# A change to a kernel

A Trainium2 kernel in raw Bass. Each change is traced through the code before it is run; then its result is given, and at the end why.

## The inputs

From the reference program:

~~~python
kernel_name = 'mk_flamingo_gated_d4_seqx_r4_f0add8'
~~~

The reference program's inputs, by name, type and shape:

~~~text
x: float32 [8, 256, 256]
ctx_768: float32 [8, 77, 192]
mask_BxS_bf1: bool [8, 256]
mask_BxS2_bf1: bool [8, 77]
g_xattn: float32 [4]
g_ffn: float32 [4]
L0_xattn_Wq: float32 [256, 128]
L0_xattn_Wk: float32 [192, 128]
L0_xattn_Wv: float32 [192, 256]
L0_xattn_W_film_in: float32 [256, 512]
L0_xattn_b_film_in: float32 [512]
L0_xattn_W_film_out: float32 [256, 512]
L0_xattn_b_film_out: float32 [512]
L0_xattn_g_norm_in: float32 [256]
L0_xattn_b_norm_in: float32 [256]
L0_xattn_g_norm_out: float32 [256]
L0_xattn_b_norm_out: float32 [256]
L0_xattn_g_ffn: float32 [256]
L0_xattn_b_ffn: float32 [256]
L0_xattn_W1: float32 [256, 1024]
L0_xattn_b1: float32 [1024]
L0_xattn_W2: float32 [1024, 256]
L0_xattn_b2: float32 [256]
L0_xattn_log_dt: float32 [256]
L0_xattn_A_re: float32 [256, 64]
L0_xattn_A_im: float32 [256, 64]
L0_xattn_C_re: float32 [256, 64]
L0_xattn_C_im: float32 [256, 64]
L0_xattn_D_skip: float32 [256]
L0_xattn_mod_gate: float32 []
L0_ffn_w_router: float32 [256, 8]
L0_ffn_w1: float32 [8, 256, 1024]
L0_ffn_b1: float32 [8, 1024]
L0_ffn_w2: float32 [8, 1024, 256]
L0_ffn_b2: float32 [8, 256]
L1_xattn_w_q: float32 [256, 1024]
L1_xattn_w_k: float32 [192, 1024]
L1_xattn_w_v: float32 [192, 1024]
L1_xattn_w_out: float32 [1024, 256]
L1_xattn_b_out: float32 [256]
L1_ffn_W1: float32 [8, 256, 1024]
L1_ffn_b1: float32 [8, 1024]
L1_ffn_W2: float32 [8, 1024, 256]
L1_ffn_b2: float32 [8, 256]
L1_ffn_Wr: float32 [256, 8]
L1_ffn_br: float32 [8]
L2_xattn_Wq: float32 [256, 1024]
L2_xattn_Wk: float32 [192, 1024]
L2_xattn_Wv: float32 [192, 1024]
L2_xattn_Wout: float32 [1024, 256]
L2_xattn_bout: float32 [256]
L2_ffn_router_w: float32 [8, 256]
L2_ffn_gate_w: float32 [8, 704, 256]
L2_ffn_up_w: float32 [8, 704, 256]
L2_ffn_down_w: float32 [8, 256, 704]
L3_xattn_Wq: float32 [256, 512]
L3_xattn_Wk: float32 [192, 512]
L3_xattn_Wv: float32 [192, 512]
L3_xattn_Wo: float32 [512, 256]
L3_xattn_bo: float32 [256]
L3_ffn_Wg: float32 [16, 256]
L3_ffn_We_gate: float32 [16, 128, 256]
L3_ffn_We_up: float32 [16, 128, 256]
L3_ffn_We_down: float32 [16, 256, 128]
L3_ffn_Ws_gate: float32 [512, 256]
L3_ffn_Ws_up: float32 [512, 256]
L3_ffn_Ws_down: float32 [256, 512]
L3_ffn_Wsg: float32 [1, 256]
~~~

## The kernel

This version passes the check below. Parts that the changes do not touch are left out, as marked.

~~~python
import math
from contextlib import ExitStack
import concourse.bass as bass
from concourse import mybir
F32 = mybir.dt.float32
F16 = mybir.dt.float16
U32 = mybir.dt.uint32
U8 = mybir.dt.uint8
ALU = mybir.AluOpType
ACT = mybir.ActivationFunctionType
X = mybir.AxisListType.X
P = 128
B, S, D = 8, 256, 256
NT = B * S // P
KD = D // P
# ... lines 16 to 22 left out
SLOT = 4096
PIECE = 2048
# ... lines 25 to 27 left out
ROUND = 12582912.0
CAPACITY = int(1.5 * B * S * 2 / 8)
TROWS, NTILE = 256, 23
PAIRS, SINGLES = 16, 7
GATHERS = 2 * PAIRS + SINGLES
STEPS3 = 24
# ... lines 34 to 44 left out
J_X0, J_F0, J_X1, J_X2, J_X3, J_SH, J_E3 = 0, 1, 2, 4, 6, 7, 8
def build(nc, a, out):
    ctx = ExitStack()
    with ctx:
# ... lines 49 to 54 left out
        raw = sb("w_raw", [P, 2, PIECE])
# ... lines 56 to 59 left out
        less = sb("less", [P, 8, 8])
        tok1 = sb("token_numbers", [P, NT])
        wsp = sb("w_split", [P, 2, 2, SLOT], F16)
# ... lines 63 to 71 left out
        ident, iota = cst[:, 0:P], cst[:, C_IOTA:C_IOTA + 16]
# ... lines 73 to 88 left out
        ps = ctx.enter_context(nc.psum_tensor("ps", [P, 8, 512], F32))
        kdram = nc.dram_tensor("s4_kernel", [D, KROW, 2], F16, kind="Internal").ap()
        xnd = nc.dram_tensor("normed_rows", [B * S, D], F32, kind="Internal").ap()
        xacc = nc.dram_tensor("residual_rows", [B * S + TROWS, D], F32, kind="Internal").ap()
        wd3 = nc.dram_tensor("split_experts_3", [16, P, 768], F32, kind="Internal").ap()
        ysd = nc.dram_tensor("expert_rows_3", [2 * STEPS3 * P, D], F32, kind="Internal").ap()
        wd = [nc.dram_tensor(f"split_experts_{l}", [8, P, (N1[l] + N2[l]) // 2], F32, kind="Internal").ap() for l in range(3)]
        class Area:
            def __init__(self, at=0):
                self.at = at
            def f32(self, *dims):
                n = math.prod(dims)
                v = arena[:, self.at:self.at + n]
                self.at += n
                assert self.at <= ARENA, self.at
                return shaped(v, dims)
            def f16(self, *dims):
                n = math.prod(dims)
                v = arena[:, self.at:self.at + n // 2].bitcast(F16)
                self.at += n // 2
                assert self.at <= ARENA, self.at
                return shaped(v, dims)
        def shaped(v, dims):
            if len(dims) == 1:
                return v
            names = "abcde"[:len(dims)]
            return v.rearrange(f"p ({' '.join(names)}) -> p {' '.join(names)}",
                               **{n: d for n, d in zip(names, dims)})
# ... lines 117 to 126 left out
        s_w = sem("weights_split")
        s_wfree = sem("weights_used")
# ... lines 129 to 137 left out
        prog = {"pe": [], "act": [], "dve": []}
# ... lines 139 to 146 left out
        def mm3(out_ap, lhs, rhs, start, stop):
            pe.matmul(out_ap, lhs(0), rhs(0), start=start, stop=False)
            pe.matmul(out_ap, lhs(0), rhs(1), start=False, stop=False)
            return pe.matmul(out_ap, lhs(1), rhs(0), start=False, stop=stop)
        def bcast(v, n):
            return v.unsqueeze(1).to_broadcast([v.shape[0], n, v.shape[1]])
        def nothing(*args):
# ... lines 154 to 159 left out
        class Norm:
# ... lines 161 to 165 left out
            def __init__(self, name, src, keep=None, affine=None, reloads=0, route=None):
                self.src, self.keep, self.affine, self.reloads, self.route = src, keep, affine, reloads, route
                self.rs = Norm.stat_runs
                Norm.stat_runs += 1
                self.rt = None
# ... lines 171 to 250 left out
        def norm_stage(n, stage):
# ... lines 252 to 256 left out
            if n.route is None:
                prog["dve"].append(lambda: barrier(dve, 2, stage))
                prog["act"].append(lambda: barrier(act, 1, stage))
# ... lines 260 to 265 stand in the diff
        route_sems = [sem("route_" + n) for n in ("logits_ready", "exp_arg_ready", "exp_ready", "chosen_ready",
                                                  "positions_ready", "tiles_ready", "one_hots_ready",
# ... lines 268 to 274 left out
        class Route:
            def __init__(self, name, layer):
                self.layer = layer
                self.col, self.E = ROUTERS[layer]
# ... lines 279 to 285 stand in the diff
                self.mx = ar.f32(NT, 8)
                self.ix = ar.f32(NT, 8)
# ... lines 288 to 300 left out
                self.wh = ar.f16(2, NT, 2) if layer < 3 else None
                self.row = ar.f32(cols)
                self.pad = ar.f32(cols)
                self.to = ar.f32(cols).bitcast(U32) if layer < 3 else None
# ... lines 305 to 317 stand in the diff
                self.less = less[:] if layer < 3 else ar.f32(16, 16)
                assert ar.at <= (ROUTE3_END if layer == 3 else ROUTE_END), ar.at
                onehot = Area(ONEHOT)
                self.oh_lo = onehot.f16(2 * NT, P)
# ... lines 322 to 324 left out
            def owners(self, at, n, cum):
                nth = iota16[0:1, 0:n].unsqueeze(2).to_broadcast([1, n, self.ne])
                dve.tensor_tensor(self.cmp[0:1, at:at + n], bcast(cum[0:1], n), nth, ALU.is_le)
            def places(self, pos):
                ne = self.ne
                dve.tensor_tensor(self.cp, self.bp, self.np, ALU.add)
                dve.tensor_scalar(self.bq, self.bp, float(PAIRS), None, ALU.min)
                dve.drain()
                dve.tensor_scalar(self.cq, self.cp, float(PAIRS), None, ALU.min)
                dve.scalar_tensor_tensor(self.bs, self.bq, -2.0, self.base, ALU.mult, ALU.add)
# ... lines 335 to 347 stand in the diff
                dve.drain()
                dve.scalar_tensor_tensor(self.pp, self.bq, float(TROWS), self.off, ALU.mult, ALU.subtract)
                dve.tensor_tensor(self.pos2, pos, bcast(self.off, NT), ALU.add)
# ... lines 351 to 355 left out
            def tiles(self):
                layer, den, ne, rows_, ntile, cols = self.layer, self.den, self.ne, self.rows_, self.nt_, self.cols_
                total = ps[:, 5, NT * ne:NT * ne + ne]
# ... lines 359 to 396 stand in the diff
                dve.tensor_reduce(self.slot, self.pr, X, ALU.add)
                dve.drain()
# ... lines 399 to 429 left out
            def lists(self):
                ne, cols = self.ne, self.cols_
                ids, w = ps[:, 6, 0:cols], wgt[:, :, 0:ne].unsqueeze(2).to_broadcast([P, NT, 2, ne])
# ... lines 433 to 465 left out
            def logits(self, t, norm):
                E, c0 = self.E, self.col
# ... lines 468 to 472 left out
            def pe_part(self):
# ... lines 474 to 498 left out
            def act_part(self):
# ... lines 500 to 508 left out
            def dve_part(self):
# ... lines 510 to 570 left out
                dve.wait_ge(self.pos, layer + 1)
# ... lines 572 to 579 left out
        TOK = 512
        NCH = B * S // TOK
        Q = TOK // P
        class Ffn:
            def __init__(self, name, job, pairs, cols, act_fn, up, down, gated, bias1, b2_row,
# ... lines 585 to 604 left out
                else:
                    self.s_up, self.s_act, self.s_upfree = before.s_up, before.s_act, before.s_upfree
                    self.s_hhi, self.s_h, self.s_hfree = before.s_hhi, before.s_h, before.s_hfree
                    self.units = before.units + NCH * before.nh
# ... lines 609 to 635 stand in the diff
                else:
                    with fori(0, self.pairs) as i:
                        steps(2 * i, 0, False, True)
# ... lines 639 to 645 stand in the diff
                        pe.wait_ge(ex.s_w1[off], 8 * i0 + 16 + 16 * ex.loads[off])
                        pe.wait_ge(ex.s_w2[off], 8 * i0 + 16 + 16 * ex.loads[off])
                    else:
                        pe.wait_ge(s_w, self.job + i0 + off + 1)
                def up(off, h, g, k, j):
                    return ex.wu(off, h, g, k, j) if ex else self.up(wsp[:, (self.job + off) % 2, h], g, k, j)
                def down(off, h, m, j):
                    return ex.wd(off, h, m, j) if ex else self.down(wsp[0:m, (self.job + off) % 2, h], j)
                def unit_up(i0, off, c, j):
# ... lines 655 to 657 left out
                    pe.wait_ge(self.s_h, n + 1)
# ... lines 659 to 664 left out
                def unit_down(i0, off, c, j):
# ... lines 666 to 669 left out
                    pe.wait_ge(self.s_h, n + 1 + self.R)
                    first = self.each or j == 0
                    final = self.each or j == self.nh - 1
                    if first:
                        pe.wait_ge(self.s_yfree, (n - self.units if self.each else step) + 1)
                    for q in range(Q):
# ... lines 676 to 682 left out
                        last = mm3(o, lambda h: self.hh[0:m, r, h, q * P:(q + 1) * P],
                                   lambda h: down(off, h, m, j),
                                   first and self.b2_row is None, final)
                    last.then_inc(self.s_hfree, 1)
                def end(i0, off):
# ... lines 688 to 701 stand in the diff
                    act.wait_ge(self.s_up, n + 1)
                    settled(act)
# ... lines 704 to 706 left out
                    to = self.hf[0:m, r, :] if self.gated else ps[0:m, bk, :]
                    act.activation(to, ps[0:m, bk, :], self.fn, scale=INV, **kw)\
                        .then_inc(self.s_act, 1)
                    act.wait_ge(self.s_upfree if self.gated else self.s_act, n + 1 + self.R)
# ... lines 711 to 718 stand in the diff
                    hf = ps[0:m, bk + 1 if self.gated else bk, :]
                    if self.gated:
                        dve.wait_ge(self.s_act, n + 1 + self.R)
                        dve.scalar_tensor_tensor(hf, hf, INV, self.hf[0:m, r, :], ALU.mult, ALU.mult)\
                            .then_inc(self.s_upfree, 1)
                    dve.wait_ge(self.s_hhi, n + 1)
                    dve.tensor_tensor(self.hh[0:m, r, 1, :], hf, self.hh[0:m, r, 0, :], ALU.subtract)\
                        .then_inc(self.s_h, 1)
                def unit_down(i0, off, c, j):
# ... lines 728 to 731 left out
                    dve.wait_ge(self.s_hfree, n + 1 + self.R)
                    for q in range(Q):
# ... lines 734 to 737 left out
                            y = ps[:, 4 + q, 0:D]
# ... lines 739 to 745 stand in the diff
                self.name, self.cols, self.fn, self.gated = name, cols, act_fn, gated
                self.route, self.norm, self.layer = route, route.norm, route.layer
                self.NH = len(cols)
                self.turn_at = self.NH - self.LAG - 3
# ... lines 750 to 761 left out
                if before is None:
                    self.s_in = [sem(name + f"_rows_gathered_{c}") for c in range(2)]
# ... lines 764 to 766 left out
                    self.s_w1 = [sem(name + f"_up_weights_{c}") for c in range(2)]
                    self.s_w2 = [sem(name + f"_down_weights_{c}") for c in range(2)]
# ... lines 769 to 772 left out
                    self.s_hfree = sem(name + "_down_done")
                    self.s_y = credit(name + "_y_copied", 2)
                    self.s_st = [sem(name + f"_rows_added_{c}") for c in range(2)]
# ... lines 776 to 788 left out
                self.s_upfree = sem(name + "_gate_product_done") if gated else None
# ... lines 790 to 811 left out
            def moved(self, t):
                return self.rows0[t % 2] + 16 * sum(len(tile_columns(n)) for n in range(t % 2, t + 1, 2))
            def loaded(self, t):
                return 16 * (t // 2 + self.loads[t % 2] + 1)
            def up_out(self, t, j, g):
                return ps[0:self.cols[j], self.part(t, j), g * TROWS:g * TROWS + self.rows(t)]
            def walk(self, eng):
# ... lines 819 to 823 left out
                for t in range(NTILE):
                    last = t == NTILE - 1
                    for j in range(NH):
                        nx = j + self.LAG
# ... lines 828 to 864 left out
        class SortedPE:
            def __init__(self, F):
                self.F, self.slot_weights = F, F.route.pe_slot_weights
            def turn(self, t):
# ... lines 869 to 877 left out
            def up(self, t, j):
# ... lines 879 to 891 left out
            def down(self, t, j):
# ... lines 893 to 907 left out
        class SortedACT:
            def __init__(self, F):
                self.F, self.slot_weights = F, nothing
            def turn(self, t):
                F, n = self.F, KD * self.F.rows(t)
                act.wait_ge(F.s_tf, F.tiles + t + 1)
                act.activation(F.xe[:, t % 2, 0, 0:n], ps[:, 6 + t % 2, 0:n], ACT.Copy).then_inc(F.s_th, 1)
            def up(self, t, j):
# ... lines 916 to 926 left out
            def down(self, t, j):
                pass
        class SortedDVE:
            def __init__(self, F):
                self.F, self.slot_weights = F, F.route.dve_slot_weights
            def turn(self, t):
                F, k, n = self.F, t % 2, KD * self.F.rows(t)
                dve.wait_ge(F.s_th, F.tiles + t + 1)
                dve.tensor_tensor(F.xe[:, k, 1, 0:n], ps[:, 6 + k, 0:n], F.xe[:, k, 0, 0:n], ALU.subtract).then_inc(F.s_tl, 1)
            def up(self, t, j):
                F, w = self.F, self.F.rows(t)
                n, m, r = F.unit(t, j), F.cols[j], F.part(t, j)
                hf = F.up_out(t, j, 1 if F.gated else 0)
# ... lines 940 to 943 left out
                dve.tensor_tensor(F.hh[0:m, r, 1, 0:w], hf, F.hh[0:m, r, 0, 0:w], ALU.subtract).then_inc(F.s_h, 1)
            def down(self, t, j):
                F, k = self.F, t % 2
                if j == F.NH - 1:
                    dve.wait_ge(F.s_hfree, F.unit(t, j) + 1)
                    dve.wait_ge(F.s_yf, F.tiles + t + 1)
# ... lines 950 to 952 left out
                    m.then_inc(F.s_y, 1)
        class SortedPool:
            def __init__(self, F, pool):
                self.F, self.pool = F, pool
            def run(self, hook):
                F, pool = self.F, self.pool
                pool.wait_ge(F.route.s_ix, F.layer + 1)
# ... lines 960 to 967 left out
            def rows(self, hook):
                F, pool = self.F, self.pool
                for t in range(NTILE):
                    if t >= 2:
                        pool.wait_ge(F.s_tf, F.tiles + t - 1)
                    for q, n in enumerate(tile_columns(t)):
                        pool.indirect_dma_start(F.xin[:, t % 2, q, :], None, xnd,
                                                bass.IndirectOffsetOnAxis(ap=F.route.ids[:, n:n + 1], axis=0))\
                            .then_inc(F.s_in[t % 2], 16)
# ... lines 977 to 982 left out
            def add(self, t):
                F, pool = self.F, self.pool
                k = t % 2
                pool.wait_ge(F.s_y, F.tiles + t + 1 + 2)
                if t == 0:
                    pool.wait_ge(F.route.s_row, F.layer + 1)
                    pool.wait_ge(s_xac, 16 * (F.layer + 2))
                else:
                    pool.wait_ge(F.s_st[1 - k], F.moved(t - 1))
                    pool.memset(spare[:, 62:63], 0.0).then_inc(F.s_yf, 1)
                for q, n in enumerate(tile_columns(t)):
                    pool.indirect_dma_start(xacc, bass.IndirectOffsetOnAxis(ap=F.route.to[:, n:n + 1], axis=0),
                                            F.ysb[:, k, q * D:(q + 1) * D], None, compute_op=ALU.add)\
                        .then_inc(F.s_st[k], 16)
        def stored(sp, step_):
            n = len([p for p in pieces if p.dram is not None and p.number <= STORES[step_]])
# ... lines 999 to 1024 stand in the diff
                    sp.dma_start(xnd[4 * c * P:4 * (c + 1) * P].rearrange("(t p) d -> p t d", p=P),
                                 self.norm.keep[:, 4 * c:4 * c + 4, :]).then_inc(s_xnd, 16)
# ... lines 1027 to 1058 stand in the diff
                    for t in range(4 * c, 4 * c + 4):
# ... lines 1060 to 1134 stand in the diff
                act.wait_ge(self.s_hfree, self.U0 + s_ + 1)
                if s_ >= 2:
# ... lines 1137 to 1169 stand in the diff
            def __init__(self, name, jobq, jobk, inner, dh, layer, merged, before=None):
                self.name, self.jobq, self.jobk = name, jobq, jobk
# ... lines 1172 to 1207 left out
                self.s_tr = before.s_tr if before else [sem(f"probs_transposed{k}") for k in range(2)]
# ... lines 1209 to 1275 left out
            def walk(self, fori, eng):
# ... lines 1277 to 1376 left out
        class AttnPE:
            def __init__(self, A):
                self.A = A
            def event(self, k, b, g, i):
                A = self.A
                T, U = b * A.G + g + i * A.G, b * A.G + g
# ... lines 1383 to 1443 left out
            def __init__(self, A):
                self.A = A
# ... lines 1446 to 1479 left out
            def __init__(self, A):
                self.A = A
# ... lines 1482 to 1532 left out
            def __init__(self, A, sp):
                self.A, self.sp = A, sp
# ... lines 1535 to 1557 left out
            def pe_part():
                for j in sorted({A.jobq, A.jobk}):
                    pe.wait_ge(s_w, j + 1)
                if not A.merged:
                    pe.wait_ge(A.s_z, 1)
                A.walk(pe.Fori, AttnPE(A))
                pe.drain().then_inc(s_wfree, len({A.jobq, A.jobk}))
                barrier(pe, 0, stage)
            def act_part():
                if not A.merged:
                    act.wait_ge(A.s_z, 1)
                A.walk(act.Fori, AttnACT(A))
                barrier(act, 1, stage)
# ... lines 1571 to 1728 left out
            def pe_part(self):
                pe.wait_ge(self.s_t, 1)
                for g in range(D // 8):
                    l = self.e2[:, 8 * g:8 * g + 8, :].rearrange("p d a -> p (d a)")
                    r = self.e1[:, 8 * g:8 * g + 8, :].rearrange("p d a -> p (d a)")
                    m = pe.matmul(ps[:, g // 4, (g % 4) * P:(g % 4 + 1) * P], l, r, start=True, stop=True)
                    if g % 4 == 3:
                        m.then_inc(self.s_k, 1)
# ... lines 1737 to 1794 left out
            def walk(self, fori, step):
                step(-1, False, False, True)
                step(0, False, True, True)
                with fori(0, B - 2) as i:
                    step(i + 1, True, True, True)
                step(B - 1, True, True, False)
                step(B, True, False, False)
            def pe_part(self):
                pe.wait_ge(s_w, J_X0 + 1)
                pe.wait_ge(self.s_z, 1)
                self.walk(pe.Fori, self.pe_step)
# ... lines 1806 to 1855 left out
            def act_part(self):
                act.wait_ge(self.s_z, 1)
                self.walk(act.Fori, self.act_step)
# ... lines 1859 to 1995 left out
        class Conv:
            def __init__(self):
                self.s_t = [sem(f"toeplitz_loaded_{r}") for r in range(TR)]
                self.s_tfree = credit("toeplitz_used", TR)
                self.s_y = sem("conv_full")
                self.s_yfree = credit("conv_bank_free", TR)
            def act_part(self):
# ... lines 2003 to 2009 left out
            def pe_part(self):
# ... lines 2011 to 2027 left out
            def dve_part(self):
# ... lines 2029 to 2036 left out
        s_rows = sem("rows_loaded")
        N_CONST, N_ROWS = 16 * 8, 16
        stage = [0]
        def finish_stage():
            n = stage[0]
            prog["dve"].append(lambda: barrier(dve, 2, n))
            prog["act"].append(lambda: barrier(act, 1, n))
            prog["pe"].append(lambda: barrier(pe, 0, n))
            stage[0] += 1
        def norm(n):
# ... lines 2047 to 2101 left out
        def route(layer):
# ... lines 2103 to 2111 left out
        def experts(F, dense=None):
            def act_part():
                F.walk(SortedACT(F))
                F.added(act)
                for c in range(4):
                    act.dma_start(x[:, 4 * c:4 * c + 4, :], xacc[4 * c * P:4 * (c + 1) * P].rearrange("(t p) d -> p t d", p=P))\
                        .then_inc(s_xr[c], 16)
# ... lines 2119 to 2121 left out
            def pe_dense():
                F.route.pe_slot_weights()
                pe.wait_ge(F.route.s_row, F.layer + 1)
# ... lines 2125 to 2139 left out
        def ffn(f):
            prog["dve"].append(f.dve_part)
            prog["act"].append(f.act_part)
            prog["pe"].append(f.pe_part)
# ... lines 2144 to 2150 left out
        e1 = Sorted("moe1", [P] * 8, ACT.Gelu, False, route(1))
# ... lines 2152 to 2157 left out
        e2 = Sorted("moe2", cols2, ACT.Silu, True, route(2), before=e0)
# ... lines 2159 to 2162 left out
        stage[0] += 1
        r3 = route(3)
# ... lines 2165 to 2176 stand in the diff
                self.src, self.rows, self.n, self.job, self.at = src, rows_, n, job, at
                self.first, self.last, self.dram = first, last, dram
                self.number = len(pieces)
                self.staged = sum(p.dram is not None for p in pieces)
                self.last_of_group = False
                pieces.append(self)
# ... lines 2183 to 2189 left out
        def halves(name):
# ... lines 2191 to 2221 left out
        for F, ps_ in HOOKS.items():
# ... lines 2223 to 2226 left out
        def sp_piece(sp):
            def load(n):
# ... lines 2229 to 2231 left out
                sp.dma_start(raw[0:p.rows, n % 2, 0:p.n], p.src).then_inc(s_raw[n % 2], 16)
            def store(n):
                if n < 0 or pieces[n].dram is None:
                    return
                p = pieces[n]
                sp.wait_ge(s_pc, n + 1)
                sp.dma_start(p.dram.rearrange("p (h n) -> p h n", h=2), stg[:, p.staged % 2, :, 0:p.n].bitcast(F32))\
                    .then_inc(s_sto[p.staged % 2], 16)
# ... lines 2240 to 2294 left out
        def _(sp):
# ... lines 2296 to 2326 left out
            load, store = sp_piece(sp)
# ... lines 2328 to 2438 left out
        return c(np.concatenate(parts, axis=-1))
# ... lines 2440 to 2492 left out
~~~

## The check

Each version is built for the chip and then run in the instruction-level simulator with its race detector on. The run must end, and the outputs must be finite and agree with the reference within bounds. A version can fail by a data race, a semaphore race, a deadlock, NaN or inf, wrong values, a read of memory that it has not written, or a refusal by the build. The simulator fills memory that was never written with NaN and refuses most reads of bytes that still belong to an earlier tile.

## Change 1, to the kernel above

~~~diff
--- before.py
+++ after.py
@@ -260,6 +260,7 @@
                 prog["pe"].append(lambda: barrier(pe, 0, stage))
         ROUTE_END = 3072
         ROUTE3_END = 4608
+        SPARSE_AREA = 4096
         WORK = ROUTE_END
         WSLOT = WORK + 5120
         ONEHOT = WSLOT + 8704
@@ -279,7 +280,7 @@
                 self.full, self.arg, self.ex, self.sel, self.pos, self.s_te, self.s_oh, self.s_tk, self.s_ls, self.s_ix, \
                     self.s_wr, self.s_wl, self.s_row = route_sems
                 ne = self.ne = 16 if layer == 3 else 8
-                self.rows_, self.nt_, self.cols_ = (P, 2 * STEPS3, 2 * STEPS3) if layer == 3 else (P, NTILE, GATHERS)
+                self.rows_, self.nt_, self.cols_ = (P, 2 * PAIRS, 2 * STEPS3) if layer == 3 else (P, NTILE, GATHERS)
                 ntile, cols = self.nt_, self.cols_
                 ar = Area()
                 self.L = ar.f32(NT, 17)
@@ -305,13 +306,13 @@
                 self.from_ = ar.f32(NT, 2).bitcast(U32) if layer == 3 else None
                 self.wsl = ar.f32(cols) if layer < 3 else None
                 self.nt, self.base, self.cum = (ar.f32(ne) for _ in range(3))
-                if layer < 3:
-                    self.np, self.bp, self.cp, self.bq, self.cq, self.bs, self.cs, self.pp, self.over, self.lim, self.off = \
-                        (ar.f32(ne) for _ in range(11))
-                    self.cp88 = ar.f32(ne, ne)
-                    self.inpair = self.pr[:, :, 0, :]
+                self.singles = SINGLES if layer < 3 else PAIRS
+                self.np, self.bp, self.cp, self.bq, self.cq, self.bs, self.cs, self.pp, self.over, self.lim, self.off = \
+                    (ar.f32(ne) for _ in range(11))
+                self.inpair = self.pr[:, :, 0, :]
                 self.c88 = ar.f32(ne, ne)
                 self.cmp = ar.f32(ntile, ne)
+                self.cp88 = shaped(self.cmp.rearrange("p a b -> p (a b)")[:, 0:ne * ne], (ne, ne))
                 self.tef, self.tel = ar.f32(ntile + 1), ar.f32(ntile + 1)
                 self.te = ar.f32(ntile + 1).bitcast(U32)
                 self.ids = ar.f32(cols).bitcast(U32)
@@ -335,13 +336,15 @@
                 dve.drain()
                 dve.scalar_tensor_tensor(self.cs, self.cq, -2.0, self.cum, ALU.mult, ALU.add)
                 dve.tensor_tensor(self.pp, self.cq, self.bq, ALU.subtract)
-                dve.tensor_scalar(self.over, self.bs, SINGLES - 0.5, float(P * (SINGLES + 2)), ALU.is_gt, ALU.mult)
+                if self.singles < PAIRS:
+                    dve.tensor_scalar(self.over, self.bs, SINGLES - 0.5, float(P * (SINGLES + 2)), ALU.is_gt, ALU.mult)
                 dve.tensor_scalar(self.off, self.bs, float(P), float(PAIRS * TROWS), ALU.mult, ALU.add)
                 self.owners(0, PAIRS, self.cq)
                 dve.drain()
                 dve.tensor_scalar(self.lim, self.pp, float(TROWS), None, ALU.mult)
-                dve.tensor_tensor(self.off, self.off, self.over, ALU.subtract)
-                self.owners(PAIRS, SINGLES, self.cs)
+                if self.singles < PAIRS:
+                    dve.tensor_tensor(self.off, self.off, self.over, ALU.subtract)
+                self.owners(PAIRS, self.singles, self.cs)
                 dve.drain()
                 dve.tensor_tensor(self.off, self.off, self.lim, ALU.subtract)
                 dve.tensor_tensor(self.inpair, pos, bcast(self.lim, NT), ALU.is_lt)
@@ -359,38 +362,28 @@
                 pos = ps[:, 5, 0:NT * ne].rearrange("p (t e) -> p t e", t=NT)
                 tef, tel = self.tef[0:1, 0:ntile], self.tel[0:1, 0:ntile]
                 dve.tensor_scalar(self.nt, total, 1.0 / P, (P - 1.0) / P - 0.5 + 0.5 / P, ALU.mult, ALU.add)
-                if layer < 3:
-                    dve.tensor_scalar(self.np, total, 1.0 / TROWS, (P - 1.0) / TROWS - 0.5 + 0.5 / TROWS, ALU.mult, ALU.add)
+                dve.tensor_scalar(self.np, total, 1.0 / TROWS, (P - 1.0) / TROWS - 0.5 + 0.5 / TROWS, ALU.mult, ALU.add)
                 if layer == 1:
                     dve.tensor_reduce(den[:, 1:2], total, X, ALU.add)
                 dve.drain()
                 dve.tensor_scalar(self.nt, self.nt, ROUND, None, ALU.add)
-                if layer < 3:
-                    dve.tensor_scalar(self.np, self.np, ROUND, None, ALU.add)
+                dve.tensor_scalar(self.np, self.np, ROUND, None, ALU.add)
                 if layer == 1:
                     dve.tensor_scalar(den[:, 2:3], den[:, 1:2], 2.0 * B * S + 0.5, None, ALU.is_lt)
                 dve.drain()
                 dve.tensor_scalar(self.nt, self.nt, ROUND, None, ALU.subtract)
-                if layer < 3:
-                    dve.tensor_scalar(self.np, self.np, ROUND, None, ALU.subtract)
+                dve.tensor_scalar(self.np, self.np, ROUND, None, ALU.subtract)
                 if layer == 1:
                     dve.tensor_copy(fits[:, 1:2], den[0:1, 2:3])
                 dve.drain()
                 dve.tensor_tensor(self.c88, bcast(self.nt, ne), self.less, ALU.mult)
-                if layer < 3:
-                    dve.tensor_tensor(self.cp88, bcast(self.np, ne), self.less, ALU.mult)
+                dve.tensor_tensor(self.cp88, bcast(self.np, ne), self.less, ALU.mult)
                 dve.drain()
                 dve.tensor_reduce(self.base, self.c88, X, ALU.add)
-                if layer < 3:
-                    dve.tensor_reduce(self.bp, self.cp88, X, ALU.add)
+                dve.tensor_reduce(self.bp, self.cp88, X, ALU.add)
                 dve.drain()
                 dve.tensor_tensor(self.cum, self.base, self.nt, ALU.add)
-                if layer == 3:
-                    dve.scalar_tensor_tensor(self.pos2, bcast(self.base, NT), float(P), pos, ALU.mult, ALU.add)
-                    dve.drain()
-                    self.owners(0, ntile, self.cum)
-                else:
-                    self.places(pos)
+                self.places(pos)
                 dve.tensor_tensor(self.pr, self.oh, self.pos2.unsqueeze(2).to_broadcast([P, NT, 2, ne]), ALU.mult)
                 dve.drain()
                 dve.tensor_reduce(tef, self.cmp[0:1], X, ALU.add)
@@ -609,27 +602,34 @@
                 self.s_yfree = credit(name + "_y_free", 2 if each else 1)
             def bank(self, j):
                 return 2 * (j % 2) if self.gated else j % 4
-            def schedule(self, fori, unit_up, unit_down, begin, end):
+            def schedule(self, fori, unit_up, unit_down, begin, end, span):
                 nh, lag = self.nh, self.lag
+                c0, c1 = span
+                def middle(i0, off, c):
+                    for j in range(nh):
+                        nx = j + lag
+                        unit_up(i0, off, c, nx) if nx < nh else unit_up(i0, off, c + 1, nx - nh)
+                        unit_down(i0, off, c, j)
                 def steps(i0, off, cont_in, cont_out):
                     if not cont_in:
                         begin(i0, off)
                         for j in range(lag):
-                            unit_up(i0, off, 0, j)
-                    with fori(0, NCH - 1) as c:
-                        for j in range(nh):
-                            nx = j + lag
-                            unit_up(i0, off, c, nx) if nx < nh else unit_up(i0, off, c + 1, nx - nh)
-                            unit_down(i0, off, c, j)
+                            unit_up(i0, off, c0, j)
+                    if c1 - c0 == NCH:
+                        with fori(0, NCH - 1) as c:
+                            middle(i0, off, c)
+                    else:
+                        for c in range(c0, c1 - 1):
+                            middle(i0, off, c)
                     for j in range(nh):
                         nx = j + lag
                         if nx < nh:
-                            unit_up(i0, off, NCH - 1, nx)
+                            unit_up(i0, off, c1 - 1, nx)
                         elif cont_out:
                             if nx == nh:
                                 begin(i0, off + 1)
                             unit_up(i0, off + 1, 0, nx - nh)
-                        unit_down(i0, off, NCH - 1, j)
+                        unit_down(i0, off, c1 - 1, j)
                     end(i0, off)
                 if self.single:
                     steps(0, 0, False, False)
@@ -639,7 +639,7 @@
                         steps(2 * i, 1, True, False)
             def unit(self, i0, off, c, j):
                 return ((i0 + off) * NCH + c) * self.nh + j + self.units
-            def pe_part(self):
+            def pe_part(self, span=(0, NCH)):
                 ex = self.experts
                 def begin(i0, off):
                     if ex:
@@ -688,14 +688,14 @@
                     if ex:
                         pe.drain().then_inc(ex.s_act, ex.NH)
                         pe.drain().then_inc(ex.s_hfree, ex.NH)
-                    else:
+                    elif span[1] == NCH:
                         pe.drain().then_inc(s_wfree, 1)
-                self.schedule(pe.Fori, unit_up, unit_down, begin, end)
+                self.schedule(pe.Fori, unit_up, unit_down, begin, end, span)
                 if ex:
                     for t in range(8, NTILE):
                         begin(t // 2 * 2, t % 2)
                         end(0, 0)
-            def act_part(self):
+            def act_part(self, span=(0, NCH)):
                 def unit_up(i0, off, c, j):
                     n = self.unit(i0, off, c, j)
                     m, r, bk = self.cols[j], j % self.R, self.bank(j)
@@ -711,8 +711,8 @@
                     act.wait_ge(self.s_hfree, n + 1)
                     act.activation(self.hh[0:m, r, 0, :], ps[0:m, bk + 1 if self.gated else bk, :], ACT.Copy)\
                         .then_inc(self.s_hhi, 1)
-                self.schedule(act.Fori, unit_up, nothing, nothing, nothing)
-            def dve_part(self):
+                self.schedule(act.Fori, unit_up, nothing, nothing, nothing, span)
+            def dve_part(self, span=(0, NCH), behind=nothing):
                 def unit_up(i0, off, c, j):
                     n = self.unit(i0, off, c, j)
                     m, r, bk = self.cols[j], j % self.R, self.bank(j)
@@ -739,7 +739,8 @@
                         i = dve.scalar_tensor_tensor(self.dst[:, t, :], y, self.weight(t, i0 + off, j),
                                                      self.dst[:, t, :], ALU.mult, ALU.add)
                     i.then_inc(self.s_yfree, 1)
-                self.schedule(dve.Fori, unit_up, unit_down, nothing, nothing)
+                    behind(c)
+                self.schedule(dve.Fori, unit_up, unit_down, nothing, nothing, span)
         class Sorted:
             R, CR, LAG = 4, 4, 3
             def __init__(self, name, cols, act_fn, gated, route, before=None):
@@ -999,26 +1000,42 @@
             for c in range(2):
                 sp.wait_ge(s_sto[c], 16 * ((n + 1 - c) // 2))
         class Sparse:
-            def __init__(self, route, prev):
-                self.route, self.norm = route, route.norm
+            R, LAG = 4, 2
+            def __init__(self, route, prev, shared):
+                self.route, self.norm, self.shared = route, route.norm, shared
                 at = Area(ROUTE3_END)
                 self.xin = at.f32(2 * STEPS3, D)
                 assert at.at <= ONEHOT
                 self.yv = Area(ROUTE3_END).f32(2, NT, D)
                 ar = Area(ONEHOT)
                 self.xe = ar.f16(2, 2, 2 * 2 * P)
-                self.hh = ar.f16(2, 2, 2 * P)
-                self.hf = ar.f32(2, 2 * P)
+                self.hh = ar.f16(self.R, 2, 2 * P)
+                self.hf = ar.f32(self.R, 2 * P)
                 self.ysb = ar.f32(2, 2, D)
-                self.w = wsp[:].rearrange("p a h n -> p (a h n)")[:, 0:8 * 1536].rearrange("p (s h n) -> p s h n", s=8, h=2)
+                assert ar.at <= ONEHOT + SPARSE_AREA
+                self.halves = [wsp[:, 0].rearrange("p h n -> p (h n)"), raw[:].rearrange("p a n -> p (a n)").bitcast(F16)]
                 self.s_tf, self.s_th, self.s_tl, self.s_up, self.s_act = prev.s_tf, prev.s_th, prev.s_tl, prev.s_up, prev.s_act
                 self.s_upfree, self.s_hhi, self.s_h, self.s_hfree, self.s_y = \
                     prev.s_upfree, prev.s_hhi, prev.s_h, prev.s_hfree, prev.s_y
-                self.s_in, self.s_st = prev.s_in, prev.s_st
+                self.s_rows = prev.s_in + prev.s_st
                 self.s_w = [prev.s_w1[0], prev.s_w2[0], prev.s_w1[1], prev.s_w2[1]]
                 self.rounds = [prev.loads[c] + (NTILE + 1 - c) // 2 for c in range(2)]
                 self.moved = [prev.moved(NTILE - 1), prev.moved(NTILE - 2)]
                 self.T0, self.U0, self.F0 = prev.tiles + NTILE, prev.units + NTILE * prev.NH, NTILE * prev.NH
+                self.loads = [(s_, n) for s_ in range(STEPS3) for n in self.tiles(s_)]
+            def tiles(self, s_):
+                return [PAIRS + s_ // 3 * 2, PAIRS + s_ // 3 * 2 + 1] if s_ % 3 == 2 else [s_ - s_ // 3]
+            def column(self, s_):
+                n = self.tiles(s_)[0]
+                return PAIRS + n if n >= PAIRS else 2 * n
+            def w(self, s_, k):
+                n = self.tiles(s_)
+                i = self.loads.index((s_, n[k % len(n)])) % 8
+                return self.halves[i // 4][:, 1536 * (i % 4):1536 * (i % 4 + 1)].rearrange("p (h n) -> p h n", h=2)
+            def loaded(self, s_):
+                return 16 * (self.rounds[s_ % 4 // 2] + sum(len(self.tiles(n)) for n in range(s_ % 4, s_ + 1, 4)))
+            def stored(self, s_):
+                return 16 * (3 + s_ // 2 + 1)
             def sp_part(self, sp):
                 for c in range(4):
                     sp.wait_ge(self.norm.xn, self.norm.rt + 4 * c + 4)
@@ -1027,32 +1044,35 @@
                 stored(sp, self)
                 sp.wait_ge(s_wfree, J_X3 + 1)
                 sp.wait_ge(self.route.s_te, 4)
-                for t in range(2 * STEPS3):
-                    e = sp.value_load(self.route.te[0:1, t:t + 1], min_val=0, max_val=15)
-                    if t == 5:
-                        sp.wait_ge(s_wfree, J_SH + 1)
-                    if t >= 8:
-                        if t % 2 == 0:
-                            self.store(sp, t // 2 - 4)
-                        sp.wait_ge(self.s_hfree, self.U0 + t // 2 - 3)
-                    sp.dma_start(self.w[:, t % 8].rearrange("p h n -> p (h n)").bitcast(F32),
-                                 wd3[bass.ds(e, 1)].rearrange("e p n -> (e p) n")).then_inc(self.s_w[t // 2 % 4], 16)
-                for s_ in range(STEPS3 - 4, STEPS3):
+                first = 0
+                for i, (s_, n) in enumerate(self.loads):
+                    e = sp.value_load(self.route.te[0:1, n:n + 1], min_val=0, max_val=15)
+                    if i >= 8:
+                        before = self.loads[i - 8][0]
+                        for old in range(first, before):
+                            self.store(sp, old)
+                        first = before
+                        sp.wait_ge(self.s_hfree, self.U0 + before + 1)
+                    sp.dma_start(self.w(s_, n - self.tiles(s_)[0]).rearrange("p h n -> p (h n)").bitcast(F32),
+                                 wd3[bass.ds(e, 1)].rearrange("e p n -> (e p) n")).then_inc(self.s_w[s_ % 4], 16)
+                for s_ in range(first, STEPS3):
                     self.store(sp, s_)
                 for c in range(4):
                     sp.wait_ge(self.s_h, self.U0 + 4 + STEPS3 + c + 1)
                     sp.dma_start(out[:, 4 * c:4 * c + 4, :], x[:, 4 * c:4 * c + 4, :]).then_inc(s_out, 16)
             def store(self, sp, s_):
+                at = self.column(s_) * P
                 sp.wait_ge(self.s_y, self.T0 + 2 + s_ + 1)
-                sp.dma_start(ysd[2 * s_ * P:2 * (s_ + 1) * P].rearrange("(k p) d -> p k d", p=P), self.ysb[:, s_ % 2])\
+                sp.dma_start(ysd[at:at + 2 * P].rearrange("(k p) d -> p k d", p=P), self.ysb[:, s_ % 2])\
                     .then_inc(s_xr[s_ % 2], 16)
             def pool_part(self, pool):
                 pool.wait_ge(self.route.s_ix, 4)
                 pool.wait_ge(s_xnd, 64 * 4)
-                for t in range(2 * STEPS3):
-                    pool.indirect_dma_start(self.xin[:, t, :], None, xnd,
-                                            bass.IndirectOffsetOnAxis(ap=self.route.ids[:, t:t + 1], axis=0))\
-                        .then_inc(self.s_in[t % 2], 16)
+                for s_ in range(STEPS3):
+                    for t in range(self.column(s_), self.column(s_) + 2):
+                        pool.indirect_dma_start(self.xin[:, t, :], None, xnd,
+                                                bass.IndirectOffsetOnAxis(ap=self.route.ids[:, t:t + 1], axis=0))\
+                            .then_inc(self.s_rows[s_ // 6], 16)
                 for r in range(2):
                     pool.wait_ge(s_xr[r], self.stored(STEPS3 - 1))
                 for c in range(4):
@@ -1060,75 +1080,71 @@
                         for j in range(2):
                             pool.indirect_dma_start(self.yv[:, j, t, :], None, ysd,
                                                     bass.IndirectOffsetOnAxis(ap=self.route.from_[:, t, j:j + 1], axis=0))\
-                                .then_inc(self.s_yv(c), 16)
-            def s_yv(self, c):
-                return self.s_in[c] if c < 2 else self.s_st[c - 2]
-            def stored(self, s_):
-                return 16 * (3 + s_ // 2 + 1)
+                                .then_inc(self.s_rows[c], 16)
+            def walk(self, turn, up, down):
+                turn(0)
+                turn(1)
+                for s_ in range(self.LAG):
+                    up(s_)
+                    turn(s_ + 2)
+                for s_ in range(STEPS3):
+                    if s_ + self.LAG < STEPS3:
+                        up(s_ + self.LAG)
+                    if s_ + self.LAG + 2 < STEPS3:
+                        turn(s_ + self.LAG + 2)
+                    down(s_)
             def pe_part(self):
-                for c in range(2):
-                    pe.wait_ge(self.s_in[c], self.moved[c] + 16 * STEPS3)
-                self.pe_turn(0)
-                self.pe_turn(1)
-                self.pe_up(0)
-                for s_ in range(STEPS3):
-                    if s_ + 2 < STEPS3:
-                        self.pe_turn(s_ + 2)
-                    if s_ + 1 < STEPS3:
-                        self.pe_up(s_ + 1)
-                    self.pe_down(s_)
+                pe.wait_ge(self.shared.s_yfree, 2)
+                self.walk(self.pe_turn, self.pe_up, self.pe_down)
+                pe.wait_ge(self.s_y, self.T0 + 2 + STEPS3)
             def pe_turn(self, s_):
+                if s_ % 6 == 0:
+                    pe.wait_ge(self.s_rows[s_ // 6], self.moved[s_ // 6 % 2] + 16 * 12)
                 pe.wait_ge(self.s_tl, self.T0 + s_ + 1)
+                at = self.column(s_)
                 for d in range(KD):
                     for k in range(2):
                         m = pe.transpose(ps[:, 6 + s_ % 2, (2 * d + k) * P:(2 * d + k + 1) * P],
-                                         self.xin[:, 2 * s_ + k, d * P:(d + 1) * P], ident)
+                                         self.xin[:, at + k, d * P:(d + 1) * P], ident)
                 m.then_inc(self.s_tf, 1)
             def pe_up(self, s_):
-                r = s_ % 2
+                r = s_ % self.R
+                n = len(self.tiles(s_))
+                width = 2 * P // n
                 pe.wait_ge(self.s_w[s_ % 4], self.loaded(s_))
                 pe.wait_ge(self.s_tl, self.T0 + 2 + s_ + 1)
-                pe.wait_ge(self.s_h, self.U0 + 4 + s_ - 1)
-                for k in range(2):
+                pe.wait_ge(self.s_h, self.U0 + 4 + s_ + 1 - self.R)
+                for k in range(n):
                     for g in range(2):
-                        o = ps[:, r, (2 * g + k) * P:(2 * g + k + 1) * P]
+                        o = ps[:, r, 2 * g * P + k * width:2 * g * P + (k + 1) * width]
                         for d in range(KD):
                             at = g * D + d * P
-                            m = mm3(o, lambda h: self.w[:, (2 * s_ + k) % 8, h, at:at + P],
-                                    lambda h: self.xe[:, r, h, (2 * d + k) * P:(2 * d + k + 1) * P], d == 0, d == KD - 1)
+                            m = mm3(o, lambda h: self.w(s_, k)[:, h, at:at + P],
+                                    lambda h: self.xe[:, s_ % 2, h, 2 * d * P + k * width:2 * d * P + (k + 1) * width],
+                                    d == 0, d == KD - 1)
                 m.then_inc(self.s_up, 1)
-            def loaded(self, s_):
-                return 16 * self.rounds[s_ % 4 // 2] + 32 * (s_ // 4 + 1)
             def pe_down(self, s_):
-                r = s_ % 2
+                r = s_ % self.R
                 pe.wait_ge(self.s_h, self.U0 + 4 + s_ + 1)
                 pe.wait_ge(self.s_y, self.T0 + 2 + s_ - 1)
                 for k in range(2):
-                    m = mm3(ps[:, 4 + r, k * D:(k + 1) * D], lambda h: self.hh[:, r, h, k * P:(k + 1) * P],
-                            lambda h: self.w[:, (2 * s_ + k) % 8, h, 2 * D:3 * D], True, True)
+                    m = mm3(ps[:, 4 + s_ % 2, k * D:(k + 1) * D], lambda h: self.hh[:, r, h, k * P:(k + 1) * P],
+                            lambda h: self.w(s_, k)[:, h, 2 * D:3 * D], True, True)
                 m.then_inc(self.s_hfree, 1)
             def act_part(self):
-                self.act_turn(0)
-                self.act_turn(1)
-                self.act_up(0)
-                for s_ in range(STEPS3):
-                    if s_ + 2 < STEPS3:
-                        self.act_turn(s_ + 2)
-                    if s_ + 1 < STEPS3:
-                        self.act_up(s_ + 1)
-                    self.act_y(s_)
+                self.walk(self.act_turn, self.act_up, self.act_y)
             def act_turn(self, s_):
                 act.wait_ge(self.s_tf, self.T0 + s_ + 1)
                 if s_ >= 2:
                     act.wait_ge(self.s_up, self.U0 + s_ - 1)
                 act.activation(self.xe[:, s_ % 2, 0, :], ps[:, 6 + s_ % 2, :], ACT.Copy).then_inc(self.s_th, 1)
             def act_up(self, s_):
-                r = s_ % 2
+                r = s_ % self.R
                 act.wait_ge(self.s_up, self.U0 + s_ + 1)
-                act.wait_ge(self.s_upfree, self.F0 + s_ - 1)
+                act.wait_ge(self.s_upfree, self.F0 + s_ + 1 - self.R)
                 act.activation(self.hf[:, r, :], ps[:, r, 0:2 * P], ACT.Silu, scale=INV).then_inc(self.s_act, 1)
                 act.wait_ge(self.s_upfree, self.F0 + s_ + 1)
-                act.wait_ge(self.s_hfree, self.U0 + s_ - 1)
+                act.wait_ge(self.s_hfree, self.U0 + s_ + 1 - self.R)
                 act.activation(self.hh[:, r, 0, :], ps[:, r, 2 * P:4 * P], ACT.Copy).then_inc(self.s_hhi, 1)
             def act_y(self, s_):
                 r = s_ % 2
@@ -1137,33 +1153,26 @@
                     act.wait_ge(s_xr[r], self.stored(s_ - 2))
                 act.activation(self.ysb[:, r].rearrange("p k d -> p (k d)"), ps[:, 4 + r, :], ACT.Copy).then_inc(self.s_y, 1)
             def dve_part(self):
-                self.dve_turn(0)
-                self.dve_turn(1)
-                self.dve_up(0)
-                for s_ in range(STEPS3):
-                    if s_ + 2 < STEPS3:
-                        self.dve_turn(s_ + 2)
-                    if s_ + 1 < STEPS3:
-                        self.dve_up(s_ + 1)
-                for c in range(4):
-                    dve.wait_ge(self.s_yv(c), self.moved[c % 2] + (16 * STEPS3 if c < 2 else 0) + 128)
-                    for t in range(4 * c, 4 * c + 4):
-                        for j in range(2):
-                            m = dve.scalar_tensor_tensor(x[:, t, :], self.yv[:, j, t, :], self.route.w2[:, t, j:j + 1],
-                                                         x[:, t, :], ALU.mult, ALU.add)
-                            dve.drain()
-                    m.then_inc(self.s_h, 1)
+                self.walk(self.dve_turn, self.dve_up, nothing)
             def dve_turn(self, s_):
                 r = s_ % 2
                 dve.wait_ge(self.s_th, self.T0 + s_ + 1)
                 dve.tensor_tensor(self.xe[:, r, 1, :], ps[:, 6 + r, :], self.xe[:, r, 0, :], ALU.subtract).then_inc(self.s_tl, 1)
             def dve_up(self, s_):
-                r = s_ % 2
+                r = s_ % self.R
                 hf = ps[:, r, 2 * P:4 * P]
                 dve.wait_ge(self.s_act, self.U0 + s_ + 1)
                 dve.scalar_tensor_tensor(hf, hf, INV, self.hf[:, r, :], ALU.mult, ALU.mult).then_inc(self.s_upfree, 1)
                 dve.wait_ge(self.s_hhi, self.U0 + s_ + 1)
                 dve.tensor_tensor(self.hh[:, r, 1, :], hf, self.hh[:, r, 0, :], ALU.subtract).then_inc(self.s_h, 1)
+            def combine(self, c):
+                dve.wait_ge(self.s_rows[c], self.moved[c % 2] + 16 * 12 + 128)
+                for j in range(2):
+                    for t in range(4 * c, 4 * c + 4):
+                        m = dve.scalar_tensor_tensor(x[:, t, :], self.yv[:, j, t, :], self.route.w2[:, t, j:j + 1],
+                                                     x[:, t, :], ALU.mult, ALU.add)
+                    dve.drain()
+                m.then_inc(self.s_h, 1)
         def fits_of(eng, layer):
             return eng.value_load(fits[0:1, layer:layer + 1], min_val=0, max_val=1)
         class Attn:
@@ -2165,12 +2174,28 @@
         up3s = lambda w, g, k, j: w[:, g * 1024 + k * 512 + j * P:g * 1024 + k * 512 + (j + 1) * P]
         down3s = lambda w, j: w[:, 2048 + j * D:2048 + (j + 1) * D]
         shared = lambda t, e, j: wgt[:, bass.ds(t, 1), 16:17].rearrange("p a b -> p (a b)")
-        ffn(Ffn("shared3", J_SH, 0, [P] * 4, ACT.Silu, up3s, down3s, True, None, None, shared, x, single=True, area=r3.end))
-        finish_stage()
-        e3 = Sparse(r3, e2)
-        prog["dve"].append(e3.dve_part)
-        prog["act"].append(e3.act_part)
-        prog["pe"].append(e3.pe_part)
+        f3 = Ffn("shared3", J_SH, 0, [P] * 4, ACT.Silu, up3s, down3s, True, None, None, shared, x, single=True,
+                 area=max(r3.end, ONEHOT + SPARSE_AREA))
+        e3 = Sparse(r3, e2, f3)
+        def pe_last():
+            f3.pe_part((0, 1))
+            e3.pe_part()
+            f3.pe_part((1, NCH))
+        def act_last():
+            f3.act_part((0, 1))
+            e3.act_part()
+            f3.act_part((1, NCH))
+        def dve_last():
+            def behind(c):
+                dve.drain()
+                e3.combine(c - 1)
+            f3.dve_part((0, 1))
+            e3.dve_part()
+            f3.dve_part((1, NCH), behind)
+            e3.combine(NCH - 1)
+        prog["pe"].append(pe_last)
+        prog["act"].append(act_last)
+        prog["dve"].append(dve_last)
         finish_stage()
         class Piece:
             def __init__(self, src, rows_, n, job=None, at=0, first=False, last=False, dram=None):
~~~

### Trace

1. The hunks, in the diff's order.
 - Route: adds `SPARSE_AREA = 4096`. Layer 3 gets `nt_` 32 instead of 48. `np`..`off` now exist on every layer, and `cp88` becomes a view of `cmp`. `places` runs for layer 3 as well, and so do the lines of `tiles` that stood under `if layer < 3`.
 - Ffn: `schedule` takes a `span`, `end` releases `s_wfree` only for the last span, and `dve_part` takes `behind`.
 - Sparse: rings go to `R = 4`. `xin`, `xe`, `hh`, `hf`, `ysb` are laid out anew. Weights move to `wsp[:, 0]` and `raw`. Load, gather and combine counts are new.
 - Driver: `f3` is split around `e3` with no barrier between. `f3`'s area is moved.

2. Route area. For layer 3 the eleven vectors add 11*16 = 176 words. `cmp` shrinks from 48*16 = 768 to 512, and `tef`, `tel`, `te` lose 16 each. The net is -128 words, so the printed assertion against `ROUTE3_END` is not approached by this change.

3. Does the `cp88` alias lose data? It needs 256 of 512 words on layer 3 and 64 of 184 below. It is written by `dve.tensor_tensor(self.cp88, ...)`, drained, then reduced into `bp`, then drained. `owners` first writes `cmp` later, inside `places`. The drains close it.

4. Tile numbering. `tiles(s_)` gives 0, 1, [16,17], 2, 3, [18,19], ... and for s_=22 and 23 gives 15 and [30,31], that is 16 pairs and 16 singles. `column` gives 2n for pairs (0..30) and 32..46 for single steps, so 48 columns are covered once each. `store` writes `at:at+2P` with the same column. For singles `off` = 128*bs + 4096 matches row 32*128. With 4096 assignments over 16 experts, remainders of 1 use at most 16 singles; remainders of 129 give 7+16 = 23 pairs, 16 kept and 7 turned into 14 singles. Dropping `over` on layer 3 looks sound.

5. Span. `f3.pe_part((0, 1))`: `begin`, ups with `c0 = 0`, no middle, then downs with `c1 - 1 = 0`. Span (1,4): `middle` for c = 1, 2, then c = 3. Unit numbers continue, since `unit` uses c. `end` increments `s_wfree` once. `unit_up` was already called with integer chunks (0 and `NCH - 1`), so integers are accepted.

6. PSUM between `f3` and `e3`. `f3` uses banks 0..3 for up and 4..7 for y; `e3` uses 0..3, 4 and 5, 6 and 7. Could PE overwrite chunk 0's y? `pe.wait_ge(self.shared.s_yfree, 2)`: the credit is 1, and one increment per chunk follows the DVE's y reads. The ups were consumed before the downs through `s_h`. On return, `pe.wait_ge(self.s_y, self.T0 + 2 + STEPS3)` covers banks 4 and 5, the last `pe_down` wait on `s_h` covers 0..3, and its transposes were read before that. Held both ways.

7. SBUF overlap. `xin`: 4608 + 48*256 = 16896 = `ONEHOT` (3072+5120+8704). At `ONEHOT`: `xe` 1024, `hh` 1024, `hf` 1024, `ysb` 1024, exactly 4096. `f3` starts at or above 20992. `ARENA` is in left-out lines, so its bound cannot be summed. Weights: `J_SH` = 7 uses `wsp[:, 1]`, while `halves[0]` is `wsp[:, 0]`, guarded by `s_wfree >= J_X3 + 1`. 4*1536 = 6144 of 8192 fits each half. Lines showing the last split of `raw` are left out.

8. Rings of 4. `pe_up(s)` waits for `s_h >= U0+4+s-3`, so unit s-4 has left bank s%4. `act_up` waits `s_upfree >= F0+s-3` for `hf` and `s_hfree >= U0+s-3` for `hh`. Both name unit s-4. `xe` stays two deep, and `act_turn(s)` waits `s_up >= U0+s-1`, so up(s-2) has read it.

9. Deadlock? PE runs turn 0, 1, up0, turn2, up1, turn3, up2, turn4, down0; ACT and DVE walk alike. SP before load i stores up to `before - 1` and then waits for `down(before)`. That needs loads to step `before+2`, at most four indices from the first load of `before`, while seven are already issued. It also needs y(before-2), which needs store(before-4), issued earlier. No cycle appears.

10. Weight semaphores, the loads run by hand. `self.loads` indices: step 0 is i=0; step 1 is 1; step 2 is 2,3; step 3 is 4; step 4 is 5; step 5 is 6,7; step 6 is 8; step 7 is 9. Each load increments `self.s_w[s_ % 4]` by 16. The guard is `if i >= 8:`, so loads 0..7 go out with no wait between them. Step 0 and step 4 both increment `s_w[0]`; steps 1 and 5 both increment `s_w[1]`.

11. Can the wait tell them apart? `loaded(0)` = 16*(rounds[0] + 1), `loaded(4)` = 16*(rounds[0] + 2). `pe_up(0)` waits for the former while load 5 may be in flight. Its increments count equally, so step 0's wait can pass with some engines of load 0 still writing. The Trainium skill's DMA page states that two DMAs in flight sharing one semaphore can meet a wait early, and that completion is not FIFO for an issuing engine. Issue order on SP therefore does not close it.

12. Does a later guard help? A middle trip: i=13 has step 10 (index 12 is step 9) and follows `hfree` of loads[5], step 4. Step 6's load (i=8) shares `s_w[2]` with step 10, and its use is not waited for. The last trips repeat the pattern. The removed code issued load t only after `hfree` of step `t // 2 - 4`, whose semaphore it shared, so old increments had been consumed. Eight slots now hold about six steps, but there are four semaphores. This stays open.

13. Remaining counts. `s_rows[s_ // 6]`: 12 gathers each, waited as a whole (16*12); the later 8 gathers add 128 and are issued after all y stores, hence after those waits. `s_xr[r]` increments are separated by `act_y`'s wait. `yv` overwrites `xin` only after all stores. `combine(c - 1)` runs after `dve.drain()` and drains between j. These hold.

14. Weighing. The certain defect on the printed lines is the wait on `s_w[0]` that loads 0 and 5 can both meet, at the first steps of the sparse stage. A data race on the weight tile would be its consequence, but the shared count is met first. Unseen `ARENA` and `raw` lines are lesser doubts. The forecast is a semaphore race.

Verdict before the run: it fails with a semaphore race (chance of passing: 10 in 100).

### Result

The version failed with a semaphore race.

~~~text
SemaphoreRace: PE (I-20617) waits for semaphore $180 moe0_up_weights_0 >= 400, which can be met by SP (I-2494) (incremented it to 400) and also by SP (I-2564) (incremented it to 416): on hardware the wait may pass after either.
~~~

## Trying a fix

Steps 10 to 12 found it: `moe0_up_weights_0` is `self.s_w[0]`, 400 is `loaded(0)`, and SP raises it to 400 with step 0's load and to 416 with step 4's. Each load must follow `s_hfree` of step `s_ - 4`, its semaphore's previous user.

~~~diff
--- before.py
+++ after.py
@@ -1046,8 +1046,8 @@
                 sp.wait_ge(self.route.s_te, 4)
                 first = 0
-                for i, (s_, n) in enumerate(self.loads):
+                for s_, n in self.loads:
                     e = sp.value_load(self.route.te[0:1, n:n + 1], min_val=0, max_val=15)
-                    if i >= 8:
-                        before = self.loads[i - 8][0]
+                    if s_ >= 4:
+                        before = s_ - 4
                         for old in range(first, before):
                             self.store(sp, old)
~~~

`down(s_ - 4)` follows `pe_up(s_ - 4)` and its wait, so no later increment can meet that wait. Any four consecutive steps hold at most six loads, so the slot's old user is older still and stays guarded. `down(s_ - 4)` needs loads only up to step `s_ - 2` and stores up to `s_ - 8`, all issued, so no deadlock. The main risk is a second fault over `raw` or the arena in left-out lines. Chance of passing: 77 in 100.

The patched version passed the check.

The run confirms that the patch removes the race and builds no deadlock; the patched version was not run on a chip. It cures the fault with more order than needed: only steps 4 and 5 lacked a guard, yet from step 6 on loads now wait for `s_ - 4` instead of an older step, so prefetch reaches less far. "Each load must follow" is too strong: separate semaphores for steps 4 and 5 would do.

## Why change 1 failed

The rule comes from the Trainium skill's DMA page: two DMAs in flight on one semaphore can meet a wait early, because each engine adds its own +1. In the removed loop the first eight loads covered steps 0 to 3, one semaphore each, and every later load first waited for `s_hfree` of the step four earlier. A chip is exposed too: PE could read weights of load 0 not yet landed. Not run.

The trace in hindsight. Steps 10 and 11 decided it.

Step 12 is false in "its use is not waited for": load 13 waits for `s_hfree` of step 4, and `walk` puts `up(6)` before `down(4)`, so PE has passed step 6's wait. Hence "The last trips repeat the pattern" is false too: from i=8 each load is behind its sharer's wait, and only steps 0 with 4 and 1 with 5 share unguarded.

Step 7's doubts on `ARENA` and `raw`, in left-out lines, are settled by the patched version, which keeps both and passes. Step 6 leaned on `credit`, also left out. Step 1 is false where it says that `xin` and `xe` are laid out anew: the diff leaves their declarations and start addresses as they were.

To carry over. When a prefetch ring becomes deeper or unevenly grouped, list the loads issued before the first wait and check that no two steps among them share a semaphore, unless each wait counts all the increments in flight or the later increments are ordered after those that the wait counts. For later loads, take the program order of the consumer behind the guard into account before calling the share unsafe.
